# A change to a kernel

A Trainium2 kernel in Tile for eight cores. Each change is traced through the code before it is run; then its result is given, and at the end why.

## The inputs

From the reference program:

~~~python
kernel_name = 'mk_adj_resnorm_d2_adj_128_1c81bb'
~~~

The reference program's inputs, by name, type and shape, before any split over the cores:

~~~text
x: bfloat16 [2708, 128]
adj: bfloat16 [2708, 2708]
L0_gnn_msg_w: bfloat16 [128, 256]
L0_gnn_msg_b: bfloat16 [128]
L0_gnn_upd_w: bfloat16 [128, 256]
L0_gnn_upd_b: bfloat16 [128]
L0_gnn_ln_w: bfloat16 [128]
L0_gnn_ln_b: bfloat16 [128]
L1_gnn_Wq: bfloat16 [128, 128]
L1_gnn_bq: bfloat16 [128]
L1_gnn_Wk: bfloat16 [128, 128]
L1_gnn_bk: bfloat16 [128]
L1_gnn_Wv: bfloat16 [128, 128]
L1_gnn_bv: bfloat16 [128]
L1_gnn_Ws: bfloat16 [128, 128]
L1_gnn_bs: bfloat16 [128]
L1_gnn_Wb: bfloat16 [384, 1]
~~~

## The kernel

This version passes the check below. Parts that the changes do not touch are left out, as marked.

~~~python
import contextlib
import numpy as np
import ml_dtypes
import concourse.bass as bass
import concourse.tile as tile
from concourse import mybir
BF = mybir.dt.bfloat16
F32 = mybir.dt.float32
U16 = mybir.dt.uint16
I16 = mybir.dt.int16
I32 = mybir.dt.int32
U8 = mybir.dt.uint8
A = mybir.AluOpType
AX = mybir.AxisListType
ACT = mybir.ActivationFunctionType
N = 2708
D = 128
NC = 8
R = 339
P = 113
T = 3
LAST = N - R
DUP = 7 * R - LAST
COLS = NC * R
SEG = 170
NSEG = 16
K = 24
NE = 8
E = NE * 128
ECAP = 1020
LMAX = 60.0
H, C = 4, 32
def input_shard_spec():
    return {}
def kernel(tc, ins, outs):
# ... lines 36 to 49 left out
    cparts = dict(
        ident=np.eye(128, dtype=f),
        r16=(pp[:, None] % 16 == pp[None, :] % 16).astype(f),
        maskg2=np.concatenate([maskg, 256 * maskg], 1),
# ... lines 54 to 68 left out
    with contextlib.ExitStack() as es:
# ... lines 70 to 74 left out
        def small():
            return ps_s.tile([128, 512], F32, name="ps_small")
        def big():
            return ps_b.tile([128, 512], F32, name="ps_big")
        def acc():
            return ps_a.tile([128, 512], F32, name="ps_acc")
        keyb = [cpool.tile([128, N], F32, name=f"key{t}") for t in range(2)]
        key = [keyb[t % 2][0:P] for t in range(T)]
        wide = cpool.tile([128, N], F32, name="wide")
        iotae = cpool.tile([P, E], I16, name="iotae")
        pexp = cpool.tile([128, 1], F32, name="pexp")
        CH = [(0, 4 * SEG), (4 * SEG, 8 * SEG), (8 * SEG, N)]
        def key_cols(t, c0, c1):
            lo = key[t][:].bitcast(U16).rearrange("p (c two) -> p c two", two=2)[:, :, 0]
            nc.gpsimd.iota(lo[:, c0:c1], pattern=[[1, c1 - c0]], base=c0 + (DUP if c0 >= 7 * R else 0), channel_multiplier=0)
# ... lines 90 to 95 left out
        adjb = [cpool.tile([128, N], BF, name=f"adj{t}") for t in range(T)]
        adjt = [a[0:P] for a in adjb]
        cbf = cpool.tile([128, cw], BF, name="cbf")
        xall = cpool.tile([P, NC, T, D], BF, name="xall")
        xo = cpool.tile([P, T, D], BF, name="xo")
        own = cpool.tile([P, T], F32, name="own")
        wmu = cpool.tile([128, 2, 256], BF, name="wmu")
        eidx = cpool.tile([128, NE], F32, name="eidx")
        w1 = cpool.tile([128, 5, 128], BF, name="w1")
        brow = cpool.tile([128, 7, 128], BF, name="brow")
        nc.vector.memset(brow[:], 0.0)
        bcol = cpool.tile([128, 3], BF, name="bcol")
        bc = cpool.tile([P, 5, 128], BF, name="bc")
# ... lines 109 to 123 left out
        for i, n in ((0, "Wq"), (1, "Wk"), (4, "Wv"), (3, "Ws")):
            nc.sync.dma_start(out=w1[:, i], in_=ins["L1_gnn_" + n][:, :])
        for i, n in ((0, "L0_gnn_msg_b"), (1, "L0_gnn_upd_b"), (2, "L1_gnn_bq"), (5, "L1_gnn_bs"), (3, "L1_gnn_bk"), (6, "L1_gnn_bv")):
            nc.sync.dma_start(out=brow[0:1, i], in_=ins[n][:].unsqueeze(0))
# ... lines 128 to 138 left out
        trii1 = cv["trii"][:, P - 1:P]
        ident, headsel = cv["ident"], cv["headsel"]
        steps = []
        def at(when, fn, *args):
            steps.append((when, len(steps), fn, args))
        def emit():
            for _, _, fn, args in sorted(steps, key=lambda e: e[:2]):
                fn(*args)
            steps.clear()
        V, S, G, PE = nc.vector, nc.scalar, nc.gpsimd, nc.tensor
        def lnorm_stats(src, name):
            st = wk.tile([P, nc.vector.BN_STATS_DIM], F32, name=name + "_st")
            mv = wk.tile([P, nc.vector.BN_AGGR_DIM], F32, name=name + "_mv")
            rs = wk.tile([P, 1], F32, name=name + "_rs")
            nc.vector.bn_stats(out=st[:], in_=src)
            nc.vector.bn_aggr(out=mv[:], in_=st[:])
            nc.gpsimd.tensor_scalar(out=rs[:], in0=mv[:, 1:2], scalar1=1e-5, scalar2=None, op0=A.add)
            nc.gpsimd.tensor_tensor(out=rs[:], in0=rs[:], in1=pexp[0:P], op=A.pow)
            return mv, rs
        fj = cpool.tile([P, N], BF, name="fj")
        cneg = cpool.tile([128, 2], F32, name="cneg")
        nc.vector.memset(cneg[:, 1:2], -LMAX)
        x1T = cpool.tile([128, T, 128], BF, name="x1T")
        nc.vector.memset(x1T[:, :, P:128], 0.0)
        lflag = cpool.tile([H, 1], BF, name="lflag")
        M = [cpool.tile([P, E], BF, name=f"M{t}") for t in range(T)]
        MT = [cpool.tile([128, NE, P], BF, name=f"MT{t}") for t in range(T)]
        MTa = [cpool.tile([128, NE, P], BF, name=f"MTa{t}") for t in range(T)]
        idxl = [cpool.tile([128, NE * 8], U16, name=f"idxl{t}") for t in range(T)]
        aii = [cpool.tile([P, 1], F32, name=f"aii{t}") for t in range(T)]
        dia = [cpool.tile([P, P], BF, name=f"dia{t}") for t in range(T)]
        W = 3 * K + 3
        tab = [cpool.tile([P, W], BF, name=f"tab{t}") for t in range(T)]
        rid = cpool.tile([P, 1], F32, name="rid")
# ... lines 173 to 175 left out
        cand = [cpool.tile([P, NSEG * 8], F32, name=f"cand{t}") for t in range(T)]
        deg = cpool.tile([P, T], F32, name="deg")
        ncap = cpool.tile([P, T], F32, name="ncap")
        sel = [cpool.tile([128, NE, 3], BF, name=f"sel{t}") for t in range(T)]
        selb = [cpool.tile([128, NE, W], BF, name=f"selb{t}") for t in range(T)]
        top = [cpool.tile([P, K], F32, name=f"top{t}") for t in range(T)]
        def halves(a, ty):
            return a[:].bitcast(ty).rearrange("p (k two) -> p k two", two=2)
        def key_copy(t, c0, c1, eng=S):
            (S.copy if eng is S else eng.tensor_copy)(out=halves(key[t], BF)[:, c0:c1, 1], in_=adjt[t][:, c0:c1])
        def seg_max(t, s):
            V.max(out=cand[t][:, 8 * s:8 * s + 8], in_=key[t][:, s * SEG:min(N, (s + 1) * SEG)])
        cnd = [cpool.tile([P, NSEG * 8], F32, name=f"cnd{t}") for t in range(T)]
        off = [cpool.tile([P, 2], F32, name=f"off{t}") for t in range(T)]
        dist = [cpool.tile([P, E], BF, name=f"dist{t}") for t in range(2)]
        po_t, kb_t, ohk_t, prod_t, rhs_t, pi_t, pq_t = {}, {}, {}, {}, {}, {}, {}
        def edge_chain(t, w):
            val = halves(top[t], BF)[:, :, 1]
            def c_cnd():
                V.scalar_tensor_tensor(out=cnd[t][:], in0=halves(cand[t], U16)[:, :, 0], scalar=own[:, t:t + 1], in1=cand[t][:], op0=A.not_equal, op1=A.mult)
            def c_max(k):
                V.max(out=top[t][:, 8 * k:8 * k + 8], in_=cnd[t][:])
            def c_rep(k):
                V.match_replace(out=cnd[t][:], in_to_replace=top[t][:, 8 * k:8 * k + 8], in_values=cnd[t][:], imm_value=0.0)
            def c_deg():
                vj = wk.tile([P, K], F32, name="vj")
                V.tensor_scalar(out=vj[:], in0=val, scalar1=0.0, scalar2=0.0, op0=A.is_gt, op1=A.add, accum_out=deg[:, t:t + 1])
            def c_degb():
                degb = po_t[t, 0] = wk.tile([P, 1], BF, name="degb")
                V.tensor_copy(out=degb[:], in_=deg[:, t:t + 1])
            def c_pre():
                degb = po_t[t, 0]
                po = po_t[t] = small()
                PE.matmul(po[0:P, 1:2], lhsT=cv["nsum"][0:P, 0:P], rhs=degb[:], start=True, stop=True)
                PE.matmul(po[0:P, 0:1], lhsT=cv["tri"][0:P, 0:P], rhs=degb[:], start=True, stop=True)
            def c_tab():
                b8 = top[t][:].bitcast(U8).rearrange("p (k four) -> p four k", four=4)
                G.tensor_copy(out=tab[t][:, 0:2 * K].rearrange("p (b k) -> p b k", b=2), in_=b8[:, 0:2, :])
                G.tensor_copy(out=tab[t][:, 2 * K:3 * K], in_=val)
            def c_off():
                V.tensor_copy(out=off[t][:], in_=po_t[t][0:P, 0:2])
            def c_off16():
                off16 = wk.tile([P, 1], U16, name="off16")
                V.tensor_copy(out=off16[:], in_=off[t][:, 0:1])
                V.tensor_copy(out=tab[t][:, 3 * K:3 * K + 2], in_=off16[:].bitcast(U8))
            def c_dist(h):
                S.activation(out=dist[t % 2][:, h * 512:(h + 1) * 512], in_=iotae[:, h * 512:(h + 1) * 512], func=ACT.Abs, bias=off[t][:, 1:2])
            def c_m(h):
                V.tensor_scalar(out=M[t][:, h * 512:(h + 1) * 512], in0=dist[t % 2][:, h * 512:(h + 1) * 512], scalar1=deg[:, t:t + 1], scalar2=None, op0=A.is_lt)
            def c_sel(h):
                pq = big()
                for i in range(4):
                    j = 4 * h + i
                    PE.matmul(pq[:, i * W:(i + 1) * W], lhsT=M[t][:, j * 128:(j + 1) * 128], rhs=tab[t][:], start=True, stop=True)
                S.copy(out=selb[t][:, 4 * h:4 * h + 4].rearrange("p a b -> p (a b)"), in_=pq[:, 0:4 * W])
            def c_kk():
                kk = kb_t[t, 0] = wk.tile([128, NE], F32, name="kk")
                V.scalar_tensor_tensor(out=kk[:], in0=selb[t][:, :, 3 * K + 1], scalar=-256.0, in1=eidx[:], op0=A.mult, op1=A.add)
            def c_kb():
                kb = kb_t[t] = wk.tile([128, NE], BF, name="kb")
                V.tensor_tensor(out=kb[:], in0=kb_t[t, 0][:], in1=selb[t][:, :, 3 * K], op=A.subtract)
            def c_ohk():
                ohk = ohk_t[t] = wk.tile([128, NE, K], BF, name="ohk")
                V.tensor_tensor(out=ohk[:], in0=cv["iotak"].unsqueeze(1).to_broadcast([128, NE, K]),
                                in1=kb_t[t][:].unsqueeze(2).to_broadcast([128, NE, K]), op=A.is_equal)
            def c_prod():
                prod = prod_t[t] = wk.tile([128, NE, 3, K], BF, name="prod")
                V.tensor_tensor(out=prod[:], in0=selb[t][:, :, 0:3 * K].rearrange("p i (b k) -> p i b k", b=3),
                                in1=ohk_t[t][:].unsqueeze(2).to_broadcast([128, NE, 3, K]), op=A.mult)
            def c_sum():
                with nc.allow_low_precision("one nonzero term a sum"):
                    V.tensor_reduce(out=sel[t][:], in_=prod_t[t][:], axis=AX.X, op=A.add)
            def c_rhs():
                rhs2 = rhs_t[t] = wk.tile([128, 2, NE, 8], BF, name="rhs2")
                V.tensor_tensor(out=rhs2[:], in0=sel[t][:, :, 0:2].rearrange("p i b -> p b i").unsqueeze(3).to_broadcast([128, 2, NE, 8]),
                                in1=cv["maskg2"].rearrange("p (b g) -> p b g", b=2).unsqueeze(2).to_broadcast([128, 2, NE, 8]), op=A.mult)
            def c_idx():
                pi = small()
                for b in range(2):
                    PE.matmul(pi[:, 0:NE * 8], lhsT=cv["r16"], rhs=rhs_t[t][:, b].rearrange("p a b -> p (a b)"), start=(b == 0), stop=(b == 1))
                V.tensor_copy(out=idxl[t][:], in_=pi[:, 0:NE * 8])
# ... lines 257 to 281 left out
        def mt_build(t, h):
            pt = big()[:].bitcast(BF)
            for i in range(4):
                PE.transpose(pt[:, i * 114:i * 114 + P], M[t][:, (4 * h + i) * 128:(4 * h + i + 1) * 128], ident[0:P, 0:P])
            S.copy(out=MT[t][:, 4 * h:4 * h + 4], in_=pt[:, 0:4 * 114].rearrange("k (s p) -> k s p", s=4)[:, :, 0:P])
        def mta_build(t, eng, h0, h1):
            eng.tensor_tensor(out=MTa[t][:, h0:h1], in0=MT[t][:, h0:h1], in1=sel[t][:, h0:h1, 2].unsqueeze(2).to_broadcast([128, h1 - h0, P]), op=A.mult)
        def diagonal(t):
            cdj = wk.tile([P, NSEG * 8], F32, name="cdj")
            V.scalar_tensor_tensor(out=cdj[:], in0=halves(cand[t], U16)[:, :, 0], scalar=own[:, t:t + 1], in1=halves(cand[t], BF)[:, :, 1],
                                   op0=A.is_equal, op1=A.mult, accum_out=aii[t][:])
            S.mul(out=dia[t][:], in_=ident[0:P, 0:P], mul=aii[t][:])
        NG = 4 * T
        NF = NG + 3 * T
        fl = cpool.tile([P, NF + 2 * T], F32, name="fl")
        flb = cpool.tile([P, NF + 2 * T], BF, name="flb")
        fs = cpool.tile([1, 2], F32, name="fs")
        def negatives(t, i):
            n = N // 4
            V.tensor_scalar(out=fj[:, i * n:(i + 1) * n], in0=adjt[t][:, i * n:(i + 1) * n], scalar1=0.0, scalar2=0.0, op0=A.min, op1=A.add,
                            accum_out=fl[:, 4 * t + i:4 * t + i + 1])
        def row_flags(t):
            cval = halves(cand[t], BF)[:, :, 1]
            o = NG + 3 * t
            S.activation(out=fj[:, 0:NSEG], in_=cval[:, 7::8], func=ACT.Sign, accum_out=fl[:, o:o + 1])
            S.activation(out=fj[:, 0:NSEG * 8], in_=cval, func=ACT.Sign, accum_out=fl[:, o + 1:o + 2])
            S.activation(out=fl[:, o + 2:o + 3], in_=off[t][:, 1:2], func=ACT.Relu, scale=-1.0, bias=ncap[:, t:t + 1])
            S.activation(out=fl[:, NF + t:NF + t + 1], in_=aii[t][:], func=ACT.Sign)
        def edge_caps():
            G.tensor_scalar(out=ncap[:], in0=deg[:], scalar1=-2.0 * ECAP, scalar2=None, op0=A.add)
        def core_flag():
            S.copy(out=fl[:, NF + T:NF + 2 * T], in_=deg[:])
            S.activation(out=flb[:, 0:NG], in_=fl[:, 0:NG], func=ACT.Sign, scale=-1.0)
            S.copy(out=flb[:, NG:NF + 2 * T], in_=fl[:, NG:NF + 2 * T])
            pf = small()
            PE.matmul(pf[0:1, 0:NF + 2 * T], lhsT=trii1[0:P], rhs=flb[:], start=True, stop=True)
            S.activation(out=fj[0:1, 0:2 * T], in_=pf[0:1, NF:NF + 2 * T], func=ACT.Copy, scale=-1.0, accum_out=fs[:, 0:1])
            S.activation(out=fj[0:1, 0:NF], in_=pf[0:1, 0:NF], func=ACT.Copy, accum_out=fs[:, 1:2])
            S.activation(out=yo[0:1, T * D:T * D + 1], in_=fs[:, 1:2], func=ACT.Sign, bias=fs[:, 0:1])
        G0 = [cpool.tile([128, E], BF, name=f"G0_{t}") for t in range(T)]
        for t in range(T):
            nc.vector.memset(G0[t][:, ECAP:E], 0.0)
        aggT = cpool.tile([128, T, 128], BF, name="aggT")
        nc.vector.memset(aggT[:, :, P:128], 0.0)
        x1 = cpool.tile([P, T, D], BF, name="x1")
        xb = cpool.tile([P, T, D], F32, name="xb")
        dT = cpool.tile([128, COLS], BF, name="dT")
        wT = cpool.tile([128, 4, 128], BF, name="wT")
        xoT = cpool.tile([128, T, 128], BF, name="xoT")
        nc.vector.memset(xoT[:, :, P:128], 0.0)
        s_sb = cpool.tile([P, T, D], BF, name="s_sb")
        gd = cpool.tile([P, T, D], BF, name="gd")
        def weights(w):
            pw = small()[:].bitcast(BF)
            for i in range(2):
                PE.transpose(pw[:, i * 128:(i + 1) * 128], wmu[:, w, i * 128:(i + 1) * 128], ident)
            S.copy(out=wT[:, 2 * w:2 * w + 2].rearrange("p a b -> p (a b)"), in_=pw[:, 0:256])
        def own_xT():
            px = small()[:].bitcast(BF)
            for t in range(T):
                PE.transpose(px[:, t * 114:t * 114 + P], xo[:, t, :], ident[0:P, 0:P])
            S.copy(out=xoT[:, :, 0:P], in_=px[:, 0:342].rearrange("k (t p) -> k t p", t=T)[:, :, 0:P])
        def own_s():
            psx = small()
            for t in range(T):
                o = psx[:, t * D:(t + 1) * D]
                PE.matmul(o, lhsT=xoT[:, t], rhs=wT[:, 0], start=True, stop=False)
                PE.matmul(o, lhsT=cv["row0"], rhs=brow[:, 0], start=False, stop=True)
            S.copy(out=s_sb[:].rearrange("p t d -> p (t d)"), in_=psx[0:P, 0:T * D])
        def own_d_msg():
            psd = small()
            for t in range(T):
                o = psd[:, t * D:(t + 1) * D]
                PE.matmul(o, lhsT=ident[0:P, :], rhs=s_sb[:, t], start=True, stop=False)
                PE.matmul(o, lhsT=xoT[:, t], rhs=wT[:, 1], start=False, stop=True)
            S.activation(out=gd[:].rearrange("p t d -> p (t d)"), in_=psd[0:P, 0:T * D], func=ACT.Gelu)
        xt_t = {}
        def d_xT(s):
            pt = big()[:].bitcast(BF)
            xt = xt_t[s] = wk.tile([128, 2 * T, P], BF, name="xt")
            for i in range(2 * T):
                PE.transpose(pt[:, i * 114:i * 114 + P], xall[:, s + i // T, i % T, :], ident[0:P, 0:P])
            S.copy(out=xt[:], in_=pt[:, 0:6 * 114].rearrange("k (s p) -> k s p", s=2 * T)[:, :, 0:P])
        def d_rows(s, h):
            pd = big()
            PE.matmul(pd[:, 0:R], lhsT=wT[:, 1], rhs=xt_t[s][:, h * T:(h + 1) * T], start=True, stop=True)
            S.copy(out=dT[:, (s + h) * R:(s + h + 1) * R].rearrange("k (p t) -> k t p", t=T),
                   in_=pd[:, 0:R].rearrange("k (t p) -> k t p", t=T))
        def w_prep():
            G.tensor_copy(out=w1[:, 2].rearrange("k (c h) -> k c h", h=H), in_=w1[:, 4].rearrange("k (h c) -> k c h", h=H))
            G.tensor_copy(out=brow[0:1, 4].rearrange("k (c h) -> k c h", h=H), in_=brow[0:1, 6].rearrange("k (h c) -> k c h", h=H))
        def x_bias():
            for t in range(T):
                G.tensor_tensor(out=xb[:, t], in0=xo[:, t], in1=bc[:, 1], op=A.add)
        pa_t, pm_t = {}, {}
        pp_t = {}
        def l0_pre(t, h):
            pm = pp_t[t, h] = big()
            for i in range(4):
                j = 4 * h + i
                PE.matmul(pm[:, i * D:(i + 1) * D], lhsT=M[t][:, j * 128:(j + 1) * 128], rhs=s_sb[:, t], start=(i == 0), stop=False)
        def l0_msg(t, h):
            msg = pm_t[t, h] = wk.tile([128, 4, D], BF, name=f"msg{h}")
            if (t, h) not in pp_t:
                l0_pre(t, h)
            pm = pp_t[t, h]
            for i in range(4):
                j = 4 * h + i
                PE.matmul(pm[:, i * D:(i + 1) * D], lhsT=G0[t][:, j * 128:(j + 1) * 128], rhs=ident, start=False, stop=(i == 3))
            S.activation(out=msg[:].rearrange("p a b -> p (a b)"), in_=pm[:], func=ACT.Gelu)
        def l0_agg(t, h):
            if h == 0:
                pa_t[t] = acc()
            for i in range(4):
                PE.matmul(pa_t[t][:, 0:P], lhsT=pm_t[t, h][:, i], rhs=MTa[t][:, 4 * h + i], start=(h == 0 and i == 0), stop=False)
            if h == 1:
                PE.matmul(pa_t[t][:, 0:P], lhsT=gd[:, t], rhs=dia[t][:], start=False, stop=True)
                S.copy(out=aggT[:, t, 0:P], in_=pa_t[t][:, 0:P])
        h_t = [cpool.tile([P, D], F32, name=f"h{t}") for t in range(T)]
        st_t = {}
        def u_gelu(t):
            pu = small()
            o = pu[:, 0:D]
            PE.matmul(o, lhsT=xoT[:, t], rhs=wT[:, 2], start=True, stop=False)
            PE.matmul(o, lhsT=cv["row0"], rhs=brow[:, 1], start=False, stop=False)
            PE.matmul(o, lhsT=aggT[:, t], rhs=wT[:, 3], start=False, stop=True)
            S.activation(out=h_t[t][:], in_=pu[0:P, 0:D], func=ACT.Gelu)
        def u_add(t):
            V.tensor_tensor(out=h_t[t][:], in0=h_t[t][:], in1=xo[:, t], op=A.add)
        def u_stats(t, n):
            st = st_t[t, n] = wk.tile([P, V.BN_STATS_DIM], F32, name=f"st{n}")
            V.bn_stats(out=st[:], in_=h_t[t][:])
        def u_aggr(t, n):
            mv = st_t[t, n, "mv"] = wk.tile([P, V.BN_AGGR_DIM], F32, name=f"mv{n}")
            V.bn_aggr(out=mv[:], in_=st_t[t, n][:])
        def u_rstd(t, n):
            rs = st_t[t, n, "rs"] = wk.tile([P, 1], F32, name=f"rs{n}")
            (V if t == T - 1 else G).tensor_scalar(out=rs[:], in0=st_t[t, n, "mv"][:, 1:2], scalar1=1e-5, scalar2=None, op0=A.add)
            G.tensor_tensor(out=rs[:], in0=rs[:], in1=pexp[0:P], op=A.pow)
        def u_ln1a(t):
            V.scalar_tensor_tensor(out=h_t[t][:], in0=h_t[t][:], scalar=st_t[t, 0, "mv"][:, 0:1], in1=bc[:, 0], op0=A.subtract, op1=A.mult)
        def u_ln1b(t):
            V.scalar_tensor_tensor(out=h_t[t][:], in0=h_t[t][:], scalar=st_t[t, 0, "rs"][:], in1=xb[:, t], op0=A.mult, op1=A.add)
        def u_ln2(t):
            V.tensor_scalar(out=x1[:, t], in0=h_t[t][:], scalar1=st_t[t, 1, "mv"][:, 0:1], scalar2=st_t[t, 1, "rs"][:], op0=A.subtract, op1=A.mult)
        def u_out(t):
            pt = small()[:].bitcast(BF)
            PE.transpose(pt[:, 0:P], x1[:, t], ident[0:P, 0:P])
            V.tensor_copy(out=x1T[:, t, 0:P], in_=pt[:, 0:P])
        def layer0(t, m0, m1, a0, a1, g, u, r1, r2):
            at(m0, l0_msg, t, 0)
            at(m1, l0_msg, t, 1)
            at(a0, l0_agg, t, 0)
            at(a1, l0_agg, t, 1)
            at(g, u_gelu, t)
            if u is None:
                at(r1, u_rstd, t, 0)
                at(r2, u_rstd, t, 1)
                return
            for when, fn_, a in ((u, u_add, ()), (u + .3, u_stats, (0,)), (u + .65, u_aggr, (0,)), (r1, u_rstd, (0,)), (u + .75, u_ln1a, ()),
                                 (r1 + .8, u_ln1b, ()), (r1 + 1.2, u_stats, (1,)), (r1 + 1.5, u_aggr, (1,)), (r2, u_rstd, (1,)), (r2 + .8, u_ln2, ()), (r2 + 1.2, u_out, ())):
                at(when, fn_, t, *a)
        xg = cpool.tile([128, T, NC, P], BF, name="xg")
        q = cpool.tile([P, T, D], BF, name="q")
        kvo = cpool.tile([P, T, 2 * D], BF, name="kvo")
        lii = cpool.tile([P, T, H], F32, name="lii")
        pvd = cpool.tile([P, T, D + H], BF, name="pvd")
        zb = cpool.tile([P, T], F32, name="zb")
        xrh = cpool.tile([P, T, D], F32, name="xrh")
        xs = cpool.tile([P, T, D], F32, name="xs")
        wa = cpool.tile([P, D], F32, name="wa")
        wb = cpool.tile([P, D], F32, name="wb")
        bcf = cpool.tile([128, 2], F32, name="bcf")
        kv = cpool.tile([128, COLS], F32, name="kv")
        kvb = kv[:].bitcast(BF).rearrange("k (s p t two) -> k s p t two", s=NC, t=T, two=2)
        yo = cpool.tile([P, T * D + 1], BF, name="yo")
        V.memset(yo[:, T * D:T * D + 1], 0.0)
        G1 = [cpool.tile([128, E], F32, name=f"G1_{t}") for t in range(T)]
        for t in range(T):
            nc.vector.memset(G1[t][:, ECAP:E], 0.0)
        nb = cpool.tile([128, 4], BF, name="nb")
        nn = cpool.tile([H, 4], F32, name="nn")
        ex = cpool.tile([H, 4], F32, name="ex")
        V.memset(ex[:, 0:2], 0.125)
        V.memset(ex[:, 2:4], 0.5)
        lab = [cpool.tile([128, D], F32, name=f"lab{i}") for i in range(2)]
        labb = [cpool.tile([128, D], BF, name=f"labb{i}") for i in range(2)]
        lna = cpool.tile([128, 2], F32, name="lna")
        def lb_gram():
            pw = small()
            for i in range(2):
                PE.matmul(pw[:, i * D:(i + 1) * D], lhsT=w1[:, i], rhs=w1[:, i], start=True, stop=True)
            for i in range(2):
                S.copy(out=lab[i][:], in_=pw[:, i * D:(i + 1) * D])
        def lb_mask():
            blk = headsel.unsqueeze(2).to_broadcast([128, H, C])
            for i in range(2):
                G.tensor_tensor(out=labb[i][:].rearrange("p (h c) -> p h c", h=H), in0=lab[i][:].rearrange("p (h c) -> p h c", h=H), in1=blk, op=A.mult)
                b = bcol[:, 2 - 2 * i:3 - 2 * i]
                G.tensor_tensor(out=nb[:, 2 + i:3 + i], in0=b, in1=b, op=A.mult)
        def lb_square():
            pw = small()
            for i in range(2):
                PE.matmul(pw[:, i * D:(i + 1) * D], lhsT=labb[i][:], rhs=labb[i][:], start=True, stop=True)
            for i in range(2):
                S.activation(out=lab[i][:], in_=pw[:, i * D:(i + 1) * D], func=ACT.Square, accum_out=lna[:, i:i + 1])
            S.copy(out=nb[:, 0:2], in_=lna[:])
        def lb_norm():
            pw = small()
            PE.matmul(pw[0:H, 0:4], lhsT=headsel, rhs=nb[:], start=True, stop=True)
            S.copy(out=nn[:], in_=pw[0:H, 0:4])
        def lb_bound():
            G.tensor_tensor(out=nn[:], in0=nn[:], in1=ex[:], op=A.pow)
            G.tensor_scalar(out=nn[:, 0:2], in0=nn[:, 0:2], scalar1=float(np.sqrt(D)), scalar2=None, op0=A.mult)
            G.tensor_tensor(out=nn[:, 0:2], in0=nn[:, 0:2], in1=nn[:, 2:4], op=A.add)
            G.tensor_tensor(out=nn[:, 0:1], in0=nn[:, 0:1], in1=nn[:, 1:2], op=A.mult)
        def lb_flag():
            S.activation(out=nn[:, 1:2], in_=nn[:, 0:1], func=ACT.Relu, bias=cneg[0:H, 1:2], scale=float(1.1 / np.sqrt(C)))
            S.activation(out=lflag[:], in_=nn[:, 1:2], func=ACT.Sign)
        ff = cpool.tile([1, 2], F32, name="ff")
        fi = cpool.tile([1, 1], I32, name="fi")
        def flag_count():
            pf = small()
            PE.matmul(pf[0:1, 0:NC], lhsT=trii1[0:P], rhs=yg12[:, :, 2 * D], start=True, stop=True)
            PE.matmul(pf[0:1, NC:NC + 1], lhsT=trii1[0:H], rhs=lflag[:], start=True, stop=True)
            S.activation(out=fj[0:1, 0:NC + 1], in_=pf[0:1, 0:NC + 1], func=ACT.Copy, accum_out=ff[:, 0:1])
            G.tensor_copy(out=fi[:], in_=ff[:, 0:1])
        def dense_path():
            sp = cpool
            blk = sp.tile([128, C, H], F32, name="sl_blk")
            nc.vector.tensor_copy(out=blk[:], in_=headsel.unsqueeze(1).to_broadcast([128, C, H]))
            mean = sp.tile([128, 128], F32, name="sl_mean")
            nc.vector.memset(mean[:], 1.0 / D)
            cols = sp.tile([128, 8], BF, name="sl_cols")
            for i, n in enumerate(["L0_gnn_msg_b", "L0_gnn_upd_b", "L0_gnn_ln_w", "L0_gnn_ln_b", "L1_gnn_bq", "L1_gnn_bk", "L1_gnn_bv", "L1_gnn_bs"]):
                nc.sync.dma_start(out=cols[:, i:i + 1], in_=ins[n][:].unsqueeze(1))
            wbc = sp.tile([128, 3], BF, name="sl_wbc")
            nc.sync.dma_start(out=wbc[:], in_=ins["L1_gnn_Wb"][:, :].rearrange("(a k) o -> k (a o)", a=3))
            cf = sp.tile([128, 8], F32, name="sl_cf")
            nc.vector.tensor_copy(out=cf[:], in_=cols[:])
            gw = sp.tile([128, 2], F32, name="sl_gw")
            nc.vector.tensor_tensor(out=gw[:, 0:1], in0=wbc[:, 0:1], in1=wbc[:, 2:3], op=A.add)
            nc.vector.tensor_tensor(out=gw[:, 1:2], in0=wbc[:, 1:2], in1=wbc[:, 2:3], op=A.subtract)
            x1t, ab, dn = adjb
            kT, vT = keyb[0][:].bitcast(BF)[:, 0:N], keyb[0][:].bitcast(BF)[:, N:2 * N]
            big_a, big_b = keyb[1], wide
            xc = sp.tile([128, 1], BF, name="sl_xc")
            cs = sp.tile([128, 16], F32, name="sl_cs")
            cb = sp.tile([128, 2], BF, name="sl_cb")
            qb = sp.tile([128, 128], BF, name="sl_qb")
            V = nc.vector
            nc.vector.tensor_copy(out=dn[:, 0:7 * R], in_=dT[:, 0:7 * R])
            nc.vector.tensor_copy(out=dn[:, 7 * R:N], in_=dT[:, 7 * R + DUP:COLS])
            def col_norm(dst, src, tmp):
                pn = small()
                nc.tensor.matmul(pn[:, 0:1], lhsT=mean[:], rhs=src, start=True, stop=True)
                V.tensor_tensor(out=tmp[:, 0:1], in0=src, in1=pn[:, 0:1], op=A.subtract)
                V.tensor_tensor(out=tmp[:, 1:2], in0=tmp[:, 0:1], in1=tmp[:, 0:1], op=A.mult)
                nc.tensor.matmul(pn[:, 1:2], lhsT=mean[:], rhs=tmp[:, 1:2], start=True, stop=True)
                V.tensor_scalar(out=tmp[:, 1:2], in0=pn[:, 1:2], scalar1=1e-5, scalar2=None, op0=A.add)
                nc.gpsimd.tensor_tensor(out=tmp[:, 1:2], in0=tmp[:, 1:2], in1=pexp[:], op=A.pow)
                V.tensor_tensor(out=dst, in0=tmp[:, 0:1], in1=tmp[:, 1:2], op=A.mult)
            with tc.For_i(0, N, 1) as i:
                nc.sync.dma_start(out=ab[:], in_=adj[bass.ds(i, 1), :].rearrange("o c -> (o c)").partition_broadcast(128))
                nc.sync.dma_start(out=xc[:], in_=x[bass.ds(i, 1), :].rearrange("o c -> c o"))
                pu = small()
                nc.tensor.matmul(pu[:, 0:1], lhsT=wT[:, 0], rhs=xc[:], start=True, stop=True)
                V.tensor_tensor(out=cs[:, 0:1], in0=pu[:, 0:1], in1=cf[:, 0:1], op=A.add)
                nc.scalar.activation(out=big_a[:], in_=dn[:], func=ACT.Gelu, bias=cs[:, 0:1])
                V.scalar_tensor_tensor(out=big_b[:], in0=big_a[:], scalar=1.0, in1=ab[:], op0=A.mult, op1=A.mult, accum_out=cs[:, 1:2])
                V.tensor_copy(out=cb[:, 0:1], in_=cs[:, 1:2])
                nc.tensor.matmul(pu[:, 1:2], lhsT=wT[:, 2], rhs=xc[:], start=True, stop=False)
                nc.tensor.matmul(pu[:, 1:2], lhsT=wT[:, 3], rhs=cb[:, 0:1], start=False, stop=True)
                nc.scalar.activation(out=cs[:, 2:3], in_=pu[:, 1:2], func=ACT.Gelu, bias=cf[:, 1:2])
                V.tensor_tensor(out=cs[:, 2:3], in0=cs[:, 2:3], in1=xc[:], op=A.add)
                col_norm(cs[:, 3:4], cs[:, 2:3], cs[:, 4:6])
                V.tensor_scalar(out=cs[:, 3:4], in0=cs[:, 3:4], scalar1=cf[:, 2:3], scalar2=cf[:, 3:4], op0=A.mult, op1=A.add)
                V.tensor_tensor(out=cs[:, 3:4], in0=cs[:, 3:4], in1=xc[:], op=A.add)
                col_norm(x1t[:, bass.ds(i, 1)], cs[:, 3:4], cs[:, 4:6])
            for c0 in range(0, N, 512):
                c1 = min(N, c0 + 512)
                for j, (dst, w) in enumerate(((kT, w1[:, 1]), (vT, w1[:, 2]))):
                    pk = big()
                    nc.tensor.matmul(pk[:, 0:c1 - c0], lhsT=w, rhs=x1t[:, c0:c1], start=True, stop=True)
                    V.tensor_scalar(out=dst[:, c0:c1], in0=pk[:, 0:c1 - c0], scalar1=bcf[:, j:j + 1], scalar2=None, op0=A.add)
            with tc.For_i(0, N, 1) as i:
                nc.sync.dma_start(out=ab[:], in_=adj[bass.ds(i, 1), :].rearrange("o c -> (o c)").partition_broadcast(128))
                V.tensor_copy(out=xc[:], in_=x1t[:, bass.ds(i, 1)])
                pu = small()
                nc.tensor.matmul(pu[:, 0:1], lhsT=w1[:, 0], rhs=xc[:], start=True, stop=True)
                nc.tensor.matmul(pu[:, 1:2], lhsT=w1[:, 3], rhs=xc[:], start=True, stop=True)
                V.tensor_scalar(out=cs[:, 0:1], in0=pu[:, 0:1], scalar1=cf[:, 4:5], scalar2=float(1.0 / np.sqrt(np.float32(C))), op0=A.add, op1=A.mult)
                V.tensor_tensor(out=cs[:, 1:2], in0=pu[:, 1:2], in1=cf[:, 7:8], op=A.add)
                V.tensor_scalar(out=qb[:], in0=blk[:].rearrange("p c h -> p (c h)"), scalar1=cs[:, 0:1], scalar2=None, op0=A.mult)
                V.tensor_scalar(out=big_b[:], in0=ab[:], scalar1=0.0, scalar2=-1e30, op0=A.is_equal, op1=A.mult)
                for c0 in range(0, N, 512):
                    c1 = min(N, c0 + 512)
                    pk = big()
                    nc.tensor.matmul(pk[:, 0:c1 - c0], lhsT=qb[:], rhs=kT[:, c0:c1], start=True, stop=True)
                    V.tensor_tensor(out=big_a[:, c0:c1], in0=pk[:, 0:c1 - c0], in1=big_b[:, c0:c1], op=A.add)
                V.tensor_reduce(out=cs[:, 2:3], in_=big_a[:], axis=AX.X, op=A.max)
                V.tensor_scalar(out=big_a[:], in0=big_a[:], scalar1=cs[:, 2:3], scalar2=None, op0=A.subtract)
                nc.scalar.activation(out=big_a[:], in_=big_a[:], func=ACT.Exp)
                V.scalar_tensor_tensor(out=big_b[:], in0=ab[:], scalar=0.0, in1=big_a[:], op0=A.not_equal, op1=A.mult, accum_out=cs[:, 3:4])
                V.scalar_tensor_tensor(out=big_a[:], in0=big_b[:], scalar=1.0, in1=vT[:], op0=A.mult, op1=A.mult, accum_out=cs[:, 4:5])
                V.tensor_scalar(out=cs[:, 3:4], in0=cs[:, 3:4], scalar1=1e-30, scalar2=None, op0=A.max)
                V.reciprocal(out=cs[:, 3:4], in_=cs[:, 3:4])
                V.tensor_tensor(out=cs[:, 4:5], in0=cs[:, 4:5], in1=cs[:, 3:4], op=A.mult)
                V.tensor_tensor(out=cs[:, 5:6], in0=cs[:, 4:5], in1=gw[:, 0:1], op=A.mult)
                V.scalar_tensor_tensor(out=cs[:, 5:6], in0=cs[:, 1:2], scalar=gw[:, 1:2], in1=cs[:, 5:6], op0=A.mult, op1=A.add)
                nc.tensor.matmul(pu[:, 2:3], lhsT=mean[:], rhs=cs[:, 5:6], start=True, stop=True)
                nc.scalar.activation(out=cs[:, 7:8], in_=pu[:, 2:3], func=ACT.Tanh, scale=0.5 * D)
                V.tensor_scalar(out=cs[:, 7:8], in0=cs[:, 7:8], scalar1=0.5, scalar2=0.5, op0=A.mult, op1=A.add)
                V.tensor_tensor(out=cs[:, 8:9], in0=cs[:, 1:2], in1=cs[:, 4:5], op=A.subtract)
                V.tensor_scalar(out=cs[:, 8:9], in0=cs[:, 8:9], scalar1=cs[:, 7:8], scalar2=cs[:, 4:5], op0=A.mult, op1=A.add)
                V.tensor_tensor(out=cs[:, 8:9], in0=cs[:, 8:9], in1=xc[:], op=A.add)
                col_norm(cb[:, 1:2], cs[:, 8:9], cs[:, 9:11])
                nc.sync.dma_start(out=out[bass.ds(i, 1), :].rearrange("o c -> c o"), in_=cb[:, 1:2])
        def own_proj(t):
            pq = small()
            PE.matmul(pq[:], lhsT=cv["row0"], rhs=brow[:, 2:6], start=True, stop=False)
            PE.matmul(pq[:], lhsT=x1T[:, t], rhs=w1[:, 0:4], start=False, stop=True)
            S.mul(out=q[:, t], in_=pq[0:P, 0:D], mul=float(1.0 / np.sqrt(np.float32(C))))
            S.copy(out=kvo[:, t], in_=pq[0:P, D:3 * D])
            S.mul(out=xrh[:, t], in_=pq[0:P, 3 * D:4 * D], mul=0.5)
        def own_xs(t, eng):
            eng.tensor_tensor(out=xs[:, t], in0=xrh[:, t], in1=x1[:, t], op=A.add)
        pd_t = [cpool.tile([P, 1], F32, name=f"pd{t}") for t in range(T)]
        def own_mask(t):
            G.tensor_scalar(out=pd_t[t][:], in0=aii[t][:], scalar1=0.0, scalar2=-1e4, op0=A.is_equal, op1=A.mult)
        def own_logit(t):
            lj = wk.tile([P, D], F32, name="lj")
            V.tensor_tensor(out=lj[:], in0=q[:, t], in1=kvo[:, t, 0:D], op=A.mult)
            V.tensor_reduce(out=lii[:, t], in_=lj[:].rearrange("p (h c) -> p h c", h=H), axis=AX.X, op=A.add)
        def own_exp(t):
            S.activation(out=pvd[:, t, D:D + H], in_=lii[:, t], func=ACT.Exp, bias=pd_t[t][:])
        def own_pv(t):
            V.tensor_tensor(out=pvd[:, t, 0:D].rearrange("p (c h) -> p c h", h=H), in0=kvo[:, t, D:2 * D].rearrange("p (c h) -> p c h", h=H),
                            in1=pvd[:, t, D:D + H].unsqueeze(1).to_broadcast([P, C, H]), op=A.mult)
            zj = wk.tile([P, D], F32, name="zj")
            V.scalar_tensor_tensor(out=zj[:], in0=xrh[:, t], scalar=1.0, in1=wb[:], op0=A.mult, op1=A.mult, accum_out=zb[:, t:t + 1])
        def kv_table(t, h, split):
            s = slice(h * 4, (h + 1) * 4)
            for j, w in enumerate((w1[:, 1], w1[:, 2])):
                pk = acc() if t == T - 1 and h and j else big()
                PE.matmul(pk[:, 0:452], lhsT=w, rhs=xg[:, t, s], start=True, stop=True)
                o, i = kvb[:, s, :, t, j], pk[:, 0:452].rearrange("k (s p) -> k s p", s=4)
                if split and j:
                    V.tensor_scalar(out=o, in0=i, scalar1=bcf[:, j:j + 1], scalar2=None, op0=A.add)
                else:
                    S.activation(out=o, in_=i, func=ACT.Identity, bias=bcf[:, j:j + 1])
        def layer1_gather(t):
            G.indirect_copy(G1[t][:, 0:ECAP], kv[:], idxl[t][:], True)
        qe = [cpool.tile([128, E], BF, name=f"qe{t}") for t in range(T)]
        pr_t = [cpool.tile([128, E], BF, name=f"pr{t}") for t in range(2)]
        pvp_t = [cpool.tile([128, NE, D + H], BF, name=f"pvp{t}") for t in range(2)]
        pv_t, pl_t, o_t = {}, {}, {}
        den_t = [cpool.tile([P, H], F32, name=f"den{t}") for t in range(T)]
        ot_t = [cpool.tile([P, D], F32, name=f"ot{t}") for t in range(T)]
        df_t = [cpool.tile([P, D], F32, name=f"df{t}") for t in range(T)]
        o2_t = [cpool.tile([P, D], F32, name=f"o2{t}") for t in range(T)]
        z_t = cpool.tile([P, T], F32, name="z_t")
        def a_q(t, h):
            pq = big()
            PE.matmul(pq[:], lhsT=q[:, t], rhs=M[t][:, h * 512:(h + 1) * 512], start=True, stop=True)
            S.copy(out=qe[t][:, h * 512:(h + 1) * 512], in_=pq[:])
        def gcol(t):
            return G1[t][:].bitcast(BF).rearrange("p (c two) -> p c two", two=2)
        def a_prod(t, h):
            r = slice(h * 512, (h + 1) * 512)
            V.tensor_tensor(out=pr_t[t % 2][:, r], in0=qe[t][:, r], in1=gcol(t)[:, r, 0], op=A.mult)
        def a_v(t, h):
            pv = pv_t[t, h] = big()[:].bitcast(BF)
            for i in range(4):
                PE.transpose(pv[:, i * D:(i + 1) * D], gcol(t)[:, (4 * h + i) * 128:(4 * h + i + 1) * 128, 1], ident)
        def a_logit(t, h):
            pl = small()
            for i in range(4):
                j = 4 * h + i
                PE.matmul(pl[:, i * H:(i + 1) * H], lhsT=pr_t[t % 2][:, j * 128:(j + 1) * 128], rhs=headsel, start=True, stop=True)
            S.activation(out=pvp_t[t % 2][:, 4 * h:4 * h + 4, D:D + H], in_=pl[:, 0:4 * H].rearrange("p (a b) -> p a b", b=H), func=ACT.Exp)
        def a_pv(t, h):
            g = slice(4 * h, 4 * h + 4)
            pvp = pvp_t[t % 2]
            V.tensor_tensor(out=pvp[:, g, 0:D].rearrange("p a (c h) -> p a c h", h=H), in0=pv_t[t, h][:, 0:4 * D].rearrange("p (a c h) -> p a c h", a=4, h=H),
                            in1=pvp[:, g, D:D + H].unsqueeze(2).to_broadcast([128, 4, C, H]), op=A.mult)
        def a_own(t):
            po = o_t[t] = acc()
            PE.matmul(po[0:P, 0:D + H], lhsT=ident[0:P, 0:P], rhs=pvd[:, t], start=True, stop=False)
        def a_out(t, h):
            for i in range(4):
                j = 4 * h + i
                PE.matmul(o_t[t][0:P, 0:D + H], lhsT=MT[t][:, j], rhs=pvp_t[t % 2][:, j], start=False, stop=(j == NE - 1))
        def a_den(t):
            V.tensor_scalar(out=den_t[t][:], in0=o_t[t][0:P, D:D + H], scalar1=1e-30, scalar2=2.0, op0=A.max, op1=A.mult)
        def a_rec(t):
            V.reciprocal(out=den_t[t][:], in_=den_t[t][:])
        def a_div(t):
            V.tensor_tensor(out=ot_t[t][:].rearrange("p (c h) -> p c h", h=H), in0=o_t[t][0:P, 0:D].rearrange("p (c h) -> p c h", h=H),
                            in1=den_t[t][:].unsqueeze(1).to_broadcast([P, C, H]), op=A.mult)
        def a_gate(t):
            zj = wk.tile([P, D], F32, name="zj")
            V.scalar_tensor_tensor(out=zj[:], in0=ot_t[t][:], scalar=1.0, in1=wa[:], op0=A.mult, op1=A.mult, accum_out=z_t[:, t:t + 1])
            S.activation(out=z_t[:, t:t + 1], in_=z_t[:, t:t + 1], func=ACT.Tanh, bias=zb[:, t:t + 1])
        def a_diff(t, eng):
            eng.tensor_tensor(out=df_t[t][:], in0=xrh[:, t], in1=ot_t[t][:], op=A.subtract)
        def a_sum(t, eng):
            eng.tensor_tensor(out=o2_t[t][:], in0=xs[:, t], in1=ot_t[t][:], op=A.add)
        def a_mix(t):
            V.scalar_tensor_tensor(out=df_t[t][:], in0=df_t[t][:], scalar=z_t[:, t:t + 1], in1=o2_t[t][:], op0=A.mult, op1=A.add)
        def a_stats(t):
            st = st_t[t, 2] = wk.tile([P, V.BN_STATS_DIM], F32, name="st2")
            V.bn_stats(out=st[:], in_=df_t[t][:])
        def a_ln(t):
            (V if t == T - 1 else G).tensor_scalar(out=yo[:, t * D:(t + 1) * D], in0=df_t[t][:], scalar1=st_t[t, 2, "mv"][:, 0:1], scalar2=st_t[t, 2, "rs"][:], op0=A.subtract, op1=A.mult)
        def gates():
            G.tensor_tensor(out=wa[:], in0=bc[:, 2], in1=bc[:, 4], op=A.add)
            G.tensor_tensor(out=wb[:], in0=bc[:, 3], in1=bc[:, 4], op=A.subtract)
            G.tensor_copy(out=bcf[:], in_=bcol[:, 0:2])
        z = 54.2
        e = z + 11.75
        dum = cpool.tile([1, 1], F32, name="dum")
        V.memset(dum[:], 0.0)
        at(11.0, lambda: S.activation(out=dum[:], in_=dum[:], func=ACT.Gelu))
        at(12.0, weights, 0)
        at(12.3, weights, 1)
        for i, w in enumerate((12.7, 13.3, 14.0)):
            at(w, key_copy, 0, *CH[i])
        at(15.6, key_copy, 1, 0, 8 * SEG, S)
        at(17.5, key_copy, 1, 8 * SEG, N, G)
        at(20.5, key_copy, 2, 0, 8 * SEG, G)
        at(22.1, key_copy, 2, 8 * SEG, N, G)
        for s in range(NSEG):
            at(13.5 + .25 * s, seg_max, 0, s)
            at(17.7 + .5 * s, seg_max, 1, s)
            at(26.3 + .32 * s, seg_max, 2, s)
        edge_chain(0, (17.6, 21.3, 24.0))
        edge_chain(1, (25.9, 29.4, 32.2))
        edge_chain(2, (32.0, 34.8, 37.2))
        for w, fn_, a in ((16.8, d_xT, (0,)), (17.4, d_xT, (2,)), (18.0, d_rows, (0, 0)), (18.3, d_rows, (0, 1)), (18.7, d_xT, (4,)),
                          (19.3, d_rows, (2, 0)), (19.6, d_rows, (2, 1)), (20.0, d_xT, (6,)), (22.3, d_rows, (4, 0)), (23.3, d_rows, (4, 1)),
                          (23.7, d_rows, (6, 0)), (24.0, d_rows, (6, 1)), (24.6, own_xT, ()), (25.3, own_s, ()), (26.9, own_d_msg, ()),
                          (23.7, w_prep, ()), (24.5, x_bias, ()), (25.7, gates, ()),
                          (31.0, lb_gram, ()), (33.8, lb_mask, ()), (42.0, lb_square, ()), (45.6, lb_norm, ()), (51.2, lb_bound, ()), (z + 9.5, lb_flag, ())):
            at(w, fn_, *a)
        at(32.0, diagonal, 0)
        at(28.3, mt_build, 0, 0)
        at(28.5, mt_build, 0, 1)
        at(31.6, mta_build, 0, G, 0, NE)
        layer0(0, 32.7, 33.6, 34.3, 35.1, 35.8, None, 39.0, 44.4)
        for w, fn_, a in ((36.3, u_add, (0,)), (36.4, u_stats, (0, 0)), (36.5, u_aggr, (0, 0)), (36.9, u_ln1a, (0,)),
                          (40.2, u_ln1b, (0,)), (40.4, u_stats, (0, 1)), (40.6, u_aggr, (0, 1)), (45.1, u_ln2, (0,)), (46.7, u_out, (0,))):
            at(w, fn_, *a)
        at(40.3, diagonal, 1)
        at(33.6, mt_build, 1, 0)
        at(33.7, mt_build, 1, 1)
        at(39.75, mta_build, 1, V, 0, 4)
        at(39.8, mta_build, 1, V, 4, NE)
        layer0(1, 39.8, 40.0, 41.0, 41.3, 41.8, None, 44.5, 46.15)
        for w, fn_, a in ((42.8, u_add, (1,)), (43.0, u_stats, (1, 0)), (43.2, u_aggr, (1, 0)), (43.3, u_ln1a, (1,)),
                          (45.6, u_ln1b, (1,)), (45.7, u_stats, (1, 1)), (46.1, u_aggr, (1, 1)), (47.55, u_ln2, (1,)), (47.6, u_out, (1,))):
            at(w, fn_, *a)
        at(40.7, diagonal, 2)
        at(41.9, l0_pre, 2, 0)
        at(42.1, l0_pre, 2, 1)
        at(38.5, mt_build, 2, 0)
        at(38.6, mt_build, 2, 1)
        at(40.9, mta_build, 2, V, 0, 4)
        at(41.0, mta_build, 2, V, 4, NE)
        layer0(2, 44.4, 44.8, 45.8, 46.5, 47.1, 47.2, 47.9, 49.45)
        for i, w in enumerate((41.1, 41.15, 41.2, 46.2, 48.4, 49.5, 50.9, 50.92, 50.94, 50.96, z + 2.5, z + 2.55)):
            at(w, negatives, i // 4, i % 4)
        yg0 = cpool.tile([P, NC, D], BF, name="yg0")
        yg12 = cpool.tile([P, NC, 2 * D + 1], BF, name="yg12")
        with tc.manual_schedule(), contextlib.ExitStack() as ces:
            cc = None
            def open_cc(*shared):
                nonlocal cc
                ces.close()
                cc = ces.enter_context(tc.collective(replica_groups=[list(range(NC))], shared_outs=list(shared), sems=T))
            def send(t):
                cc.remote_dma_broadcast_einops(xg[:, t], x1T[:, t, 0:P], remote_sem=cc.sems[t], repeat="R k p -> S k R p")
            def recv(t):
                cc.wait_inc(cc.sems[t], 16, acquire=[xg[:, t]])
            def dest(t):
                return yg12[:, :, (t - 1) * D:t * D + (t == T - 1)] if t else yg0[:]
            def send_out(t):
                cc.remote_dma_broadcast_einops(dest(t), yo[:, t * D:(t + 1) * D + (t == T - 1)], remote_sem=cc.sems[t], repeat="R p c -> S p R c")
            def store(*ts):
                for t in ts:
                    cc.wait_inc(cc.sems[t], 16, acquire=[dest(t)])
                y, t0, n = (yg12 if ts[0] else yg0), ts[0], len(ts)
                nc.sync.dma_start(out=out[0:7 * R, :].rearrange("(s p t) c -> p s t c", s=7, t=T)[:, :, t0:t0 + n], in_=y[:, 0:7, 0:n * D].rearrange("p s (t c) -> p s t c", c=D))
                last = out[LAST:N, :].rearrange("(p t) c -> p t c", t=T)
                p0 = [-(-(DUP - t) // T) for t in ts]
                for i, t in enumerate(ts):
                    if p0[i] < max(p0):
                        nc.sync.dma_start(out=last[p0[i]:max(p0), t], in_=y[p0[i]:max(p0), 7, i * D:(i + 1) * D])
                nc.sync.dma_start(out=last[max(p0):P, t0:t0 + n], in_=y[max(p0):P, 7, 0:n * D].rearrange("p (t c) -> p t c", c=D))
            at(45.6, open_cc, xg[:])
            at(46.8, send, 0)
            at(47.85, send, 1)
            at(51.1, send, 2)
            at(47.88, recv, 0)
            at(48.7, recv, 1)
            at(52.5, recv, 2)
            for h in range(2):
                at(47.9 + .1 * h, kv_table, 0, h, False)
                at((48.8, 50.7)[h], kv_table, 1, h, False)
                at(52.6 + .1 * h, kv_table, 2, h, True)
            at(51.0, own_proj, 0)
            at(51.05, own_proj, 1)
            at(z + .3, own_proj, 2)
            at(47.4, lambda: S.activation(out=dum[:], in_=dum[:], func=ACT.Exp))
            for t in range(T):
                at(46.3, own_mask, t)
                at(z + (.15, 1.0, 2.2)[t], own_xs, t, V)
                at((52.0, z + .1, z + 1.3)[t], own_logit, t)
                at(z + (.05, .8, 1.8)[t], own_exp, t)
                at(z + (.2, 1.1, 2.3)[t], own_pv, t)
                at(z + 3.9 * t - .2, layer1_gather, t)
                for h in range(2):
                    at(z + (.1, 1.2, 2.)[t] + .1 * h, a_q, t, h)
                at(z + (3.2, 5.6, 9.4)[t], row_flags, t)
            at(46.4, edge_caps)
            at(e + 1.9, core_flag)
            at(e - .1, lambda: open_cc(yg0[:], yg12[:]))
            for w, fn_, t, *a in (
                    (z + 4.1, a_prod, 0, 0), (z + 4.1, a_v, 0, 0), (z + 4.7, a_prod, 0, 1), (z + 4.7, a_logit, 0, 0), (z + 4.75, a_v, 0, 1), (z + 5.3, a_logit, 0, 1),
                    (z + 5.4, a_own, 0), (z + 6.0, a_pv, 0, 0), (z + 6.2, a_out, 0, 0), (z + 6.4, a_pv, 0, 1), (z + 6.6, a_out, 0, 1), (z + 7.6, a_den, 0), (z + 7.7, a_rec, 0),
                    (z + 7.75, a_div, 0), (z + 7.8, a_gate, 0),
                    (z + 7.9, a_v, 1, 0), (z + 7.95, a_prod, 1, 0), (z + 8.0, a_logit, 1, 0), (z + 8.05, a_v, 1, 1), (z + 8.5, a_prod, 1, 1), (z + 8.6, a_logit, 1, 1),
                    (z + 9.1, a_own, 1), (z + 9.1, a_pv, 1, 0), (z + 9.2, a_out, 1, 0), (z + 9.3, a_diff, 0, V), (z + 9.4, a_sum, 0, V),
                    (z + 9.5, a_pv, 1, 1), (z + 9.6, a_out, 1, 1), (z + 9.9, a_mix, 0), (z + 10.2, a_stats, 0), (z + 10.5, u_aggr, 0, 2), (z + 10.55, a_den, 1), (z + 10.7, a_rec, 1),
                    (z + 10.8, a_div, 1), (z + 11.0, a_gate, 1), (e + .15, a_diff, 1, G), (e + .2, a_sum, 1, G),
                    (e, a_v, 2, 0), (e, a_prod, 2, 0), (e + .1, u_rstd, 0, 2), (e + .4, a_logit, 2, 0), (e + .45, a_v, 2, 1), (e + 1.35, a_mix, 1), (e + .6, a_prod, 2, 1), (e + 1.1, a_logit, 2, 1),
                    (e + 2.0, a_stats, 1), (e + 1.25, a_own, 2), (e + 2.1, u_aggr, 1, 2), (e + 1.3, a_pv, 2, 0), (e + 1.4, a_out, 2, 0), (e + 2.15, u_rstd, 1, 2), (e + 1.45, a_ln, 0),
                    (e + 1.65, a_pv, 2, 1), (e + 1.7, a_out, 2, 1), (e + 1.9, send_out, 0), (e + 2.2, a_ln, 1), (e + 2.4, send_out, 1),
                    (e + 2.9, a_den, 2), (e + 3.0, a_rec, 2), (e + 3.1, a_div, 2), (e + 3.3, a_gate, 2),
                    (e + 3.5, a_diff, 2, V), (e + 3.7, a_sum, 2, V), (e + 4.1, a_mix, 2), (e + 4.5, a_stats, 2), (e + 4.8, u_aggr, 2, 2), (e + 5.0, u_rstd, 2, 2), (e + 5.8, a_ln, 2), (e + 6.0, send_out, 2)):
                at(w, fn_, t, *a)
            at(e + 4.5, store, 0)
            at(e + 7.5, store, 1, 2)
            at(e + 8., flag_count)
            emit()
        fv = nc.values_load(fi[0:1, 0:1], min_val=0, max_val=NC + H)
        with tc.If(fv > 0):
            dense_path()
~~~

## The check

Each version is built for the chip and then run in the instruction-level simulator with its race detector on. The run must end, and the outputs must be finite and agree with the reference within bounds. A version can fail by a data race, a semaphore race, a deadlock, NaN or inf, wrong values, a read of memory that it has not written, or a refusal by the build. The simulator fills memory that was never written with NaN and refuses most reads of bytes that still belong to an earlier tile. Tile gives a tile its slot at its first write; tiles of one tag take their slots in the order in which the code first writes them, while other ready work may be reordered; a deadlock over slots is found when the kernel is built.

## Change 1, to the kernel above

~~~diff
--- before.py
+++ after.py
@@ -620,10 +620,16 @@
                             in1=pvd[:, t, D:D + H].unsqueeze(1).to_broadcast([P, C, H]), op=A.mult)
             zj = wk.tile([P, D], F32, name="zj")
             V.scalar_tensor_tensor(out=zj[:], in0=xrh[:, t], scalar=1.0, in1=wb[:], op0=A.mult, op1=A.mult, accum_out=zb[:, t:t + 1])
+        def warm(n):
+            pw = acc()
+            for i in range(n):
+                PE.matmul(pw[:], lhsT=ident, rhs=w1[:, 0:4], start=True, stop=True)
         def kv_table(t, h, split):
             s = slice(h * 4, (h + 1) * 4)
             for j, w in enumerate((w1[:, 1], w1[:, 2])):
                 pk = acc() if t == T - 1 and h and j else big()
+                if (0, 0) < (t, h) < (T - 1, 0):
+                    warm(1)
                 PE.matmul(pk[:, 0:452], lhsT=w, rhs=xg[:, t, s], start=True, stop=True)
                 o, i = kvb[:, s, :, t, j], pk[:, 0:452].rearrange("k (s p) -> k s p", s=4)
                 if split and j:
@@ -790,7 +796,10 @@
                 at((48.8, 50.7)[h], kv_table, 1, h, False)
                 at(52.6 + .1 * h, kv_table, 2, h, True)
             at(51.0, own_proj, 0)
-            at(51.05, own_proj, 1)
+            at(47.2, warm, 6)
+            at(47.65, warm, 2)
+            at(51.1, warm, 3)
+            at(z + .08, own_proj, 1)
             at(z + .3, own_proj, 2)
             at(47.4, lambda: S.activation(out=dum[:], in_=dum[:], func=ACT.Exp))
             for t in range(T):
~~~

### Trace

1. The diff, hunk by hunk.
 - Hunk 1a adds `warm(n)`: one `acc()` tile (tag `ps_acc`, [128, 512] F32) and n matmuls into all of it from `ident` and `w1[:, 0:4]`.
 - Hunk 1b calls `warm(1)` in `kv_table` before the matmul when `(0, 0) < (t, h) < (T - 1, 0)`.
 - Hunk 2 schedules `warm` 6 at 47.2, 2 at 47.65 and 3 at 51.1, and moves `own_proj(1)` from 51.05 to z + .08 = 54.28. That touches `q[:, 1]`, `kvo[:, 1]`, `xrh[:, 1]` and the `ps_small` tag.

2. Operands of the added matmul. `w1` is [128, 5, 128] BF, so `w1[:, 0:4]` has 4 × 128 = 512 moving columns, and `ident` is used full, 128 wide. The output is 512 × 4 = 2048 bytes per partition, exactly the 2 KiB that the Trainium skill's PSUM page allows one matmul. `own_proj` already takes the same `w1[:, 0:4]` as rhs into a [128, 512] tile, and `d_xT`-style code and `l0_msg` use `ident` whole. Shapes are legal.

3. Are those bytes written by 47.2? Slots 0, 1, 3 and 4 of `w1` come from the four DMAs for Wq, Wk, Ws and Wv. Slot 2 comes from `w_prep` at 23.7, `out=w1[:, 2]...`. `ident` comes out of `cbf`, whose load is in left-out lines, but `weights` at 12.0 already transposes with it. All writes are recorded before the first `warm`, so Tile orders them.

4. Condition in `kv_table` by hand, with T = 3. (0,0): false. (0,1): true. (1,0) and (1,1): true. (2,0): (2,0) < (2,0) is false; (2,1): false. So `warm(1)` runs for three calls, twice each (j = 0, 1): six tiles. In each, `pk` is from `big()`, since `acc()` is taken only at (2,1) with j = 1. The warm matmul therefore never writes `pk`.

5. Can the extra `ps_acc` tiles stall on slots? The pool's depth is left out, so take the worst case of one slot. Order of first writes: `pa_t[0]` at 34.3, `pa_t[1]` at 41.0, `pa_t[2]` at 45.8, warm at 47.2, 47.65, six around 48.0, 48.8 and 50.7, 51.1, then `pk` of (2,1) at 52.7, then `a_own` at z + 5.4, z + 9.1, e + 1.25. `pa_t[2]` has its last read in `S.copy(out=aggT[:, t, 0:P], ...)` at 46.5, issued before 47.2. A warm tile has only PE writers, so its release waits on matmuls already queued. The `pk` at 52.7 is evacuated by V straight after its matmul, before `a_own(0)`. No holder's last access lies behind a later claimant, so no cycle forms even with one slot.

6. Bank conflict or accumulation damage? Warm matmuls use `start=True`, which clears bits over their whole bank. Could an open group live there? `pa_t[2]` closes with `stop=True` at 46.5, and `o_t[0]` opens at z + 5.4; two live tiles hold different banks. The six matmuls of one warm overwrite each other on PE alone, and the PSUM page says matmuls write in issue order. No reader meets them.

7. Never-read tile: `pw` is written and dropped. Nothing reads stale bytes because the next holder of the slot writes with `start=True` first: 452 columns at 52.7, of which exactly 452 are read, and `a_own` columns 0:D + H, all of which are read later.

8. Does moving `own_proj(1)` pass a reader? `own_logit(1)` reads `q[:, 1]` and `kvo[:, 1]` at z + .1 = 54.3, after 54.28. `own_exp(1)` is z + .8, `own_xs(1)` z + 1.0, `own_pv(1)` z + 1.1, `a_q(1, 0)` z + 1.2, `a_diff(1)` e + .15. The margin is narrow but the sort key puts the write first. `own_logit(0)` at 52.0 touches only t = 0.

9. Its inputs include `x1T[:, 1]`, whose columns 0:P come from `u_out(1)` at 47.6, and `brow[:, 2:6]` from its memset, DMAs and `w_prep`. Its `ps_small` tile now comes between `own_proj(0)` and `own_proj(2)` as before; its three ScalarE reads follow at once, and no step between 51.0 and 54.28 takes `small()`. ScalarE neighbours are `own_exp(0)` at 54.25 and the `a_q(0, 0)` copy at 54.3, neither dependent on it.

10. Semaphores: no `cc` wait or send moves. Warm at 47.65 precedes `send(1)` at 47.85, and warm at 51.1 sorts after `send(2)` by insertion; neither touches `xg`. The riskiest new access is `own_logit(1)`'s read only .02 after the moved write, closed by `sorted(steps, key=lambda e: e[:2])`. A pass is expected.

Verdict before the run: it passes the check (chance of passing: 94 in 100).

### Result

The version passed the check.

## Why change 1 passed

A near version read memory that it had not written, or went out of bounds:

~~~text
concourse.bass_interp.WorkerFailure: Worker process crashed during simulation: 1 (exit code 1), 2 (exit code 1), 4 (exit code 1), 5 (exit code 1), 6 (exit code 1), 7 (exit code 1), 8 (exit code 1)
Worker 1 raised RuntimeError: Attempt to read data for sbuf tensor q_247 (id: 90) accessed memory that's uninitialized
(The other workers' errors are in this exception's `raised`, and on stderr.)
~~~

From that version to this one:

~~~diff
--- before.py
+++ after.py
@@ -800,5 +800,5 @@
             at(47.65, warm, 2)
             at(51.1, warm, 3)
-            at(z + .15, own_proj, 1)
+            at(z + .08, own_proj, 1)
             at(z + .3, own_proj, 2)
             at(47.4, lambda: S.activation(out=dum[:], in_=dum[:], func=ACT.Exp))
~~~

The version holds because `own_proj(1)` still comes before its first reader. The moved line `at(z + .08, own_proj, 1)` gives 54.28, while `own_logit(1)` stands at z + .1 = 54.3. It reads `q[:, t]` and `kvo[:, t, 0:D]`. `emit` runs the steps in `sorted(steps, key=lambda e: e[:2])` order, so the `S.mul` into `q` and the `S.copy` into `kvo` are written first, and Tile orders the read after them.

The near version differs only in `at(z + .15, own_proj, 1)`, which is 54.35, after 54.3. The read of `q[:, 1]` was then traced before any write existed, so nothing could make it wait. The message says that `q_247` "accessed memory that's uninitialized". It does not name the instruction. `own_logit(1)` is likely, since `own_logit(0)` and `a_q(0, ...)` read t = 0, which `own_proj(0)` fills at 51.0, and `a_q(1, 0)` comes only at z + 1.2.

The rule comes from the code and the message: a read emitted ahead of its write has no dependence on it. The warm-up matmuls write only `acc()` tiles that nothing reads.

On a chip. No chip run of this version is shown, and a pass in the simulator leaves that open.

The trace in hindsight. The forecast was right. Step 8 decided it, by setting 54.28 against 54.3 for `own_logit(1)`; step 10 names the same pair as the riskiest, and the near version broke there.

Step 2 is false where it says "`d_xT`-style code and `l0_msg` use `ident` whole": `d_xT` passes `ident[0:P, 0:P]`, 113 by 113; `l0_msg` does pass `ident` whole, so the finding stands.

Step 5 rests on an assumed depth for `ps_acc`, whose pool line is left out, and step 9's claim about `small()` rests partly on the `edge_chain` lines that are left out. The pass settles the slot doubt for the build.

To carry over. When a producer is moved in a time-sorted list of steps, compare its new time with the earliest reader of each buffer that it writes, here `q` and `kvo` in `own_logit`, since a read emitted before its write waits for nothing.
